# A change to a kernel

A Trainium2 kernel in Tile for eight cores. Each change is traced through the code before it is run; then its result is given, and at the end why.

## The inputs

From the reference program:

~~~python
kernel_name = 'mk_macaron_d1_jaxref_r8_9aa959'
~~~

The reference program's inputs, by name, type and shape, before any split over the cores:

~~~text
L0_attn_x: bfloat16 [8, 512, 128]
L0_attn_w_q: bfloat16 [128, 128]
L0_attn_w_k: bfloat16 [128, 32]
L0_attn_w_v: bfloat16 [128, 32]
L0_attn_w_o: bfloat16 [128, 128]
L0_ffn_ln1_w: bfloat16 [128]
L0_ffn_ln1_b: bfloat16 [128]
L0_ffn_w_qkv: bfloat16 [128, 384]
L0_ffn_w_proj: bfloat16 [128, 128]
L0_ffn_ln2_w: bfloat16 [128]
L0_ffn_ln2_b: bfloat16 [128]
L0_ffn_gate_w: bfloat16 [128, 8]
L0_ffn_gate_b: bfloat16 [8]
L0_ffn_w1: bfloat16 [8, 128, 512]
L0_ffn_w2: bfloat16 [8, 512, 128]
~~~

## The kernel

This version passes the check below.

~~~python
import numpy as np
from concourse import mybir, bass
from concourse.mybir import AluOpType as A, ActivationFunctionType as F
S, D, NT = 512, 128, 4
NE, HID = 8, 512
EPS = 1e-5
F32, F16, B16 = mybir.dt.float32, mybir.dt.float16, mybir.dt.bfloat16
SCALE = 1.0 / np.sqrt(8.0)
SHIFT = 50.0
NB, WB = 2, 3
RLO, RHI = 1e-30, 1e30
def input_shard_spec():
    return {"L0_attn_x": (("core_a", "core_b", "hbm"), None, None)}
def _consts():
    c = np.zeros((128, 132 + 1024), np.float32)
    c[:, :128] = np.eye(128)
    p = np.arange(128)
    for j in range(4):
        c[:, 128 + j] = (p % 32) // 8 == j
    pos = (4 * np.arange(128)[None, :] + np.arange(4)[:, None]).reshape(-1).astype(np.float64)
    inv = 1.0 / 10000.0 ** (np.arange(4) * 2.0 / 8)
    fr = pos[None, :] * inv[p % 4][:, None]
    c[:, 132:644] = np.cos(fr)
    c[:, 644:1156] = np.sin(fr)
    return c.astype(np.float16)
def kernel(tc, ins, outs):
    nc = tc.nc
    V, G, T, SC = nc.vector, nc.gpsimd, nc.tensor, nc.scalar
    PS = bass.MemoryType.PSUM
    ctab = nc.inline_tensor(_consts(), name="ctab")
    x_in = ins["L0_attn_x"]
    with tc.tile_pool(name="const", bufs=1) as cp, tc.tile_pool(name="work", bufs=3) as wp, \
         tc.tile_pool(name="pexp", bufs=20) as pp, tc.tile_pool(name="small", bufs=4) as sp, \
         tc.tile_pool(name="ps_s", bufs=NB, space=PS) as pss, \
         tc.tile_pool(name="ps_m", bufs=1, space=PS) as psm:
        Q1, Q2 = nc.sync, nc.scalar
        xb = cp.tile([128, NT, D], B16, name="xb")
        Q1.dma_start(out=xb[:], in_=x_in[0].rearrange("(p t) d -> p t d", t=NT))
        cst = cp.tile([128, 132], F16, name="cst")
        Q2.dma_start(out=cst[:], in_=ctab[:, 0:132])
        wqkv = cp.tile([128, 384], B16, name="wqkv")
        Q2.dma_start(out=wqkv[:], in_=ins["L0_ffn_w_qkv"][:, :])
        def col(q, name):
            t = cp.tile([128, 1], B16, name=name + "_c")
            q.dma_start(out=t[:], in_=ins[name][:].rearrange("(p o) -> p o", o=1))
            return t
        ln1w, ln1b = col(Q1, "L0_ffn_ln1_w"), col(Q1, "L0_ffn_ln1_b")
        ln2w, ln2b = col(Q1, "L0_ffn_ln2_w"), col(Q1, "L0_ffn_ln2_b")
        wproj = cp.tile([128, D], B16, name="wproj")
        Q1.dma_start(out=wproj[:], in_=ins["L0_ffn_w_proj"][:, :])
        gw = cp.tile([128, NE], B16, name="gw")
        Q1.dma_start(out=gw[:], in_=ins["L0_ffn_gate_w"][:, :])
        gb = cp.tile([1, NE], B16, name="gb")
        Q1.dma_start(out=gb[:], in_=ins["L0_ffn_gate_b"][:].rearrange("(o e) -> o e", o=1))
        w1 = cp.tile([128, NE, HID], B16, name="w1")
        w2 = cp.tile([128, NE, 4, D], B16, name="w2")
        Q1.dma_start(out=w1[:], in_=ins["L0_ffn_w1"].rearrange("e d h -> d e h"))
        Q1.dma_start(out=w2[:], in_=ins["L0_ffn_w2"].rearrange("e (p c) d -> p e c d", c=4))
        awq = cp.tile([128, 128], B16, name="awq")
        awk = cp.tile([128, 32], B16, name="awk")
        awv = cp.tile([128, 32], B16, name="awv")
        awo = cp.tile([128, 128], B16, name="awo")
        rope = cp.tile([128, 1024], F16, name="rope")
        Q1.dma_start(out=awq[:], in_=ins["L0_attn_w_q"][:, :])
        Q1.dma_start(out=awk[:], in_=ins["L0_attn_w_k"][:, :])
        Q1.dma_start(out=awv[:], in_=ins["L0_attn_w_v"][:, :])
        Q1.dma_start(out=awo[:], in_=ins["L0_attn_w_o"][:, :])
        Q1.dma_start(out=rope[:], in_=ctab[:, 132:1156])
        ident = cst[:, 0:128]
        maskj = cst[:, 128:132]
        cosT, sinT = rope[:, 0:512], rope[:, 512:1024]
        neghalf = cp.tile([128, 2], F32, name="neghalf")
        V.memset(neghalf[:], -0.5)
        zero16 = cp.tile([128, 512], F16, name="zero16")
        V.memset(zero16[:], 0.0)
        iota8 = cp.tile([128, NE], F32, name="iota8")
        for e in range(NE):
            V.memset(iota8[:, e : e + 1], float(e))
        m2 = [psm.tile([128, 512], F32, name=f"m{k}") for k in range(2)]
        for w_ in range(14):
            T.matmul(m2[1][:], lhsT=zero16[:, 0:128], rhs=zero16[:], start=True, stop=True)
        ones1 = cp.tile([1, 128], F16, name="ones1")
        V.memset(ones1[:], 1.0)
        ln1w32 = cp.tile([128, 1], F32, name="ln1w32")
        V.tensor_copy(out=ln1w32[:], in_=ln1w[:])
        ln2w32 = cp.tile([128, 1], F32, name="ln2w32")
        G.tensor_copy(out=ln2w32[:], in_=ln2w[:])
        ln2b32 = cp.tile([128, 1], F32, name="ln2b32")
        G.tensor_copy(out=ln2b32[:], in_=ln2b[:])
        wf = cp.tile([128, 384], F16, name="wf")
        V.tensor_scalar(out=wf[:], in0=wqkv[:], scalar1=ln1w32[:], scalar2=None, op0=A.mult)
        bqp = m2[0][:]
        T.matmul(bqp[:, 0:1], lhsT=wqkv[:, 0:128], rhs=ln1b[:], start=True, stop=True)
        T.matmul(bqp[:, 128:256], lhsT=ln1b[:].to_broadcast([128, 128]), rhs=wqkv[:, 256:384], start=True, stop=True)
        bq = cp.tile([128, 1], F32, name="bq")
        V.tensor_copy(out=bq[:], in_=bqp[:, 0:1])
        bv = cp.tile([128, 128], F32, name="bv")
        V.tensor_copy(out=bv[:], in_=bqp[:, 128:256])
        ob = cp.tile([128, NT, D], B16, name="ob")
        rcs = cp.tile([128, 3, NT, 16], F32, name="rcs")
        wk_r = cp.tile([128, 4, 4, 8], B16, name="wk_r")
        wqs = cp.tile([128, 16, 2, 4], B16, name="wqs")
        wks = cp.tile([128, 4, 4, 2, 4], B16, name="wks")
        kv4 = awk[:].rearrange("p (g c) -> p g c", g=4)
        for j in range(4):
            G.tensor_copy(out=wk_r[:, :, j, :], in_=kv4)
        q4 = awq[:].rearrange("p (h u c) -> p h u c", h=16, u=2)
        G.tensor_scalar(out=wqs[:, :, 0, :], in0=q4[:, :, 1, :], scalar1=-1.0, scalar2=0.0, op0=A.mult, op1=A.add)
        G.tensor_copy(out=wqs[:, :, 1, :], in_=q4[:, :, 0, :])
        k4 = awk[:].rearrange("p (g u c) -> p g u c", g=4, u=2)
        for j in range(4):
            G.tensor_scalar(out=wks[:, :, j, 0, :], in0=k4[:, :, 1, :], scalar1=-1.0, scalar2=0.0, op0=A.mult, op1=A.add)
            G.tensor_copy(out=wks[:, :, j, 1, :], in_=k4[:, :, 0, :])
        wk_r2 = wk_r[:].rearrange("p g j c -> p (g j c)")
        wqs2 = wqs[:].rearrange("p h u c -> p (h u c)")
        wks2 = wks[:].rearrange("p g j u c -> p (g j u c)")
        class Att:
            pass
        atts = []
        for i in range(3):
            a = Att()
            a.q = cp.tile([128, NT, 128], F16, name=f"q{i}")
            a.k = cp.tile([128, 4, NT, 128], F16, name=f"k{i}")
            a.nv = 4 if i == 1 else 16
            a.v = cp.tile([128, NT, a.nv, 10], F16, name=f"v{i}")
            G.memset(a.v[:].bitcast(F32)[:, :, :, 4:5], 0.0)
            G.memset(a.v[:, :, :, 8:9], 1.0)
            a.ffn = i != 1
            a.shift = SHIFT if a.ffn else 0.0
            a.res = {}
            a.idx = i
            atts.append(a)
        class Model:
            pe = act = dve = 0.0
            slots = [0.0, 0.0]
            sbuf = [0.0] * NB
            acc = [0.0, 0.0, 0.0]
            next_ps = None
            cal = []
            steal = False
            suffix = ""
            cols = {4: 4000}
            light = False
            pend = []
            cur = None
            lastg = 3
            nsb = 0
        M = Model()
        INF = 1e9
        TICK, T0, WARM = 3.413, 16.4, 3060
        def warm():
            return M.cols.get(int((M.pe + T0) / TICK) - 1, 0) >= WARM
        def pe_add(cost, cols, k=1.62):
            f = 1.0 if warm() else k
            n = int((M.pe + T0) / TICK)
            M.cols[n] = M.cols.get(n, 0) + cols
            M.pe += cost * f
            return cost * f
        def ring():
            k = M.nsb % NB
            M.nsb += 1
            t_, M.sbuf[k] = M.sbuf[k], INF
            return ("s", k, pss.tile([128, WB, 4, 128], F32, tag="s", name="ps"), t_)
        def alloc():
            k = min(range(2), key=lambda j: M.slots[j])
            if M.slots[k] > M.pe + 0.03 and M.steal:
                sl = M.next_ps or (ring() if M.sbuf[M.nsb % NB] <= M.pe + 0.03 else None)
                if sl is not None:
                    M.next_ps = None
                    return sl
            M.slots[k] = INF
            return ("m", k)
        def release(sl, at):
            (M.slots if sl[0] == "m" else M.sbuf)[sl[1]] = at
        def book(base, dur):
            at = base
            M.cal = [c for c in M.cal if c[1] > M.pe - 1.0]
            if dur > 0.0:
                for b0, b1 in M.cal:
                    if at + dur <= b0:
                        break
                    at = max(at, b1)
                M.cal = sorted(M.cal + [(at, at + dur)])
            return at
        class Chain:
            def __init__(self, gen, key, ready, prio):
                self.gen, self.key, self.ready, self.prio = gen, key, ready, prio
                self.need, self.kind, self.npe, self.n = 0, "pe", 0.3, 0
        def stats(src, double, w, k, mvs):
            st = sp.tile([128, 6], F32, tag="st")
            V.bn_stats(out=st[:], in_=src)
            V.bn_aggr(out=mvs, in_=st[:])
            V.tensor_scalar(out=w[:, k : k + 1], in0=mvs[:, 1:2], scalar1=EPS, scalar2=None, op0=A.add)
            if double:
                V.tensor_scalar(out=w[:, k + 1 : k + 2], in0=mvs[:, 1:2], scalar1=1.0 + EPS, scalar2=EPS * EPS, op0=A.mult, op1=A.add)
        def rsqrt(src, double):
            n = 2 if double else 1
            mv = sp.tile([128, 2], F32, tag="mv")
            w = sp.tile([128, 2], F32, tag="w")
            stats(src, double, w, 0, mv)
            rs = sp.tile([128, 2], F32, tag="rs")
            G.tensor_tensor(out=rs[:, 0:n], in0=w[:, 0:n], in1=neghalf[:, 0:n], op=A.pow)
            return mv[:], rs[:]
        def norm(src, mv, rs, k):
            xh = wp.tile([128, 128], F16, tag="xh", bufs=5)
            V.tensor_scalar(out=xh[:], in0=src, scalar1=mv[:, 0:1], scalar2=rs[:, k : k + 1], op0=A.subtract, op1=A.mult)
            return xh
        def mt(k, n=None):
            ap = m2[k[1]][:] if k[0] == "m" else k[2][:, 0].rearrange("p j q -> p (j q)")
            return ap if n is None else ap[:, 0 : n * 128].rearrange("p (a q) -> p a q", a=n)
        def evac(out, src, dur, scale=None, bias=None):
            if M.steal:
                SC.activation(out=out, in_=src, func=F.Identity, scale=1.0 if scale is None else scale, bias=0.0 if bias is None else bias)
                M.act = max(M.act, M.pe + 0.3) + dur
                return 0.0
            if scale is None and bias is None:
                V.tensor_copy(out=out, in_=src)
            elif scale is None:
                V.tensor_scalar(out=out, in0=src, scalar1=bias, scalar2=None, op0=A.add)
            else:
                V.tensor_scalar(out=out, in0=src, scalar1=scale, scalar2=bias, op0=A.mult, op1=A.add)
            return dur
        def trans(xh, k):
            pt = mt(k).bitcast(F16)
            T.transpose(pt[:, 0:128], xh[:], ident)
            return pt
        def qkv(a, t, src, mv, rs, head):
            xh = norm(src, mv, rs, 1 if a.ffn else 0)
            av = None
            if a.ffn:
                av = wp.tile([128, 128], F32, tag="av", bufs=5)
                G.tensor_scalar(out=av[:], in0=src, scalar1=mv[:, 0:1], scalar2=rs[:, 0:1], op0=A.subtract, op1=A.mult)
            a.res[t] = (src, av)
            yield head[0], head[1], head[2], head[3], 1, "pe", 0.15
            sl = alloc()
            pt = trans(xh, sl)
            xT = wp.tile([128, 128], F16, tag="xT")
            d_ = evac(xT[:], pt[:, 0:128], 0.2)
            yield 0.1, d_, 0.55, [sl], 1, "pe", 0.25
            sl = alloc()
            pq = mt(sl, 4)
            mk = maskj.unsqueeze(2).to_broadcast([128, 4, 128])
            if a.ffn:
                T.matmul(pq[:, 1], lhsT=wf[:, 128:256], rhs=xT[:], start=True, stop=True)
                T.matmul(pq[:, 0], lhsT=wf[:, 0:128], rhs=xT[:], start=True, stop=True)
                T.matmul(pq[:, 2], lhsT=xT[:], rhs=wf[:, 256:384], start=True, stop=True)
                if t == 0 and a.idx == 0:
                    SC.activation(out=a.q[:, t], in_=pq[:, 0], func=F.Identity, bias=bq[:], scale=1.0)
                else:
                    evac(a.q[:, t], pq[:, 0], 0.25, bias=bq[:])
                V.tensor_tensor(out=a.k[:, :, t], in0=pq[:, 1:2].to_broadcast([128, 4, 128]), in1=mk, op=A.mult)
                V.tensor_tensor(out=a.v[:, t, :, 0:8], in0=pq[:, 2].rearrange("p (h c) -> p h c", h=16), in1=bv[:].rearrange("p (h c) -> p h c", h=16), op=A.add)
                yield 0.3, 1.05, 1.2, [sl], 0, "end", 0
            else:
                cs = cosT[:, t * 128 : t * 128 + 128]
                sn = sinT[:, t * 128 : t * 128 + 128]
                kr = wp.tile([128, 128], F16, tag="kr")
                for n_, w_ in enumerate((awq[:], wqs2, wk_r2, wks2)):
                    T.matmul(pq[:, n_], lhsT=w_, rhs=xT[:], start=True, stop=True)
                c1 = wp.tile([128, 2, 128], F32, tag="c1")
                c2 = wp.tile([128, 2, 128], F32, tag="c2")
                p4 = pq.rearrange("p (a b) q -> p a b q", b=2)
                V.tensor_tensor(out=c1[:], in0=p4[:, :, 0], in1=cs.unsqueeze(1).to_broadcast([128, 2, 128]), op=A.mult)
                V.tensor_tensor(out=c2[:], in0=p4[:, :, 1], in1=sn.unsqueeze(1).to_broadcast([128, 2, 128]), op=A.mult)
                V.tensor_tensor(out=kr[:], in0=c1[:, 1], in1=c2[:, 1], op=A.add)
                V.tensor_tensor(out=a.q[:, t], in0=c1[:, 0], in1=c2[:, 0], op=A.add)
                V.tensor_tensor(out=a.k[:, :, t], in0=kr[:].unsqueeze(1).to_broadcast([128, 4, 128]), in1=mk, op=A.mult)
                yield 0.4, 1.4, 0.3, [sl], 1, "pe", 0.1
                sl = alloc()
                pv_ = mt(sl)[:, 0:32].rearrange("p (h c) -> p h c", h=4)
                T.matmul(mt(sl)[:, 0:32], lhsT=xT[:], rhs=awv[:], start=True, stop=True)
                V.tensor_copy(out=a.v[:, t, :, 0:8], in_=pv_)
                yield 0.05, 0.1, 1.6, [sl], 0, "end", 0
        def scores(a, units):
            sl = M.next_ps or ring()
            M.next_ps = None
            for j in range(4):
                for b, (t, kt, g) in enumerate(units):
                    T.matmul(sl[2][:, b, j], lhsT=a.k[32 * g : 32 * g + 32, j, kt], rhs=a.q[32 * g : 32 * g + 32, t], start=True, stop=True)
            return sl
        def expo(a, ps, n):
            pe = pp.tile([128, WB, 4, 128], B16, tag="pe")
            SC.activation(out=pe[:, 0:n], in_=ps[:, 0:n], func=F.Exp, bias=-a.shift, scale=SCALE)
            return pe
        def post(i, t):
            a = atts[i]
            src, av = a.res[t]
            sl = alloc()
            acc = mt(sl)[:, 0:144].rearrange("p (h c) -> p h c", h=16)
            for n_ in range(4):
                kt, pes, _ = done[i, t][n_]
                for h in range(16):
                    T.matmul(acc[:, h], lhsT=pes[h // 4][:, h % 4], rhs=a.v[:, kt, h if a.ffn else h // 4, 0:9],
                             start=n_ == 0 and h == 0, stop=n_ == 3 and h == 15, skip_group_check=True)
                M.light = True
                if n_ < 3:
                    yield 0.27, 0.0, ("at", done[i, t][n_ + 1][2]), [], 0, "pe", 0.3
            rc = rcs[:, i, t]
            V.reciprocal(out=rc, in_=acc[:, :, 8])
            y16 = wp.tile([128, 128], F16, tag="y16")
            V.tensor_tensor(out=y16[:].rearrange("p (h c) -> p h c", h=16), in0=acc[:, :, 0:8],
                            in1=rc.unsqueeze(2).to_broadcast([128, 16, 8]), op=A.mult)
            yield 0.3, 0.4, 0.95, [sl], 1, "pe", 0.15
            sl = alloc()
            py = trans(y16, sl)
            yT = wp.tile([128, 128], F16, tag="yT")
            d_ = evac(yT[:], py[:, 0:128], 0.2)
            yield 0.1, d_, 0.55, [sl], 1, "pe", 0.15
            sl = alloc()
            z = mt(sl)
            T.matmul(z[:, 0:128], lhsT=yT[:], rhs=(wproj if a.ffn else awo)[:], start=True, stop=True)
            rn = cp.tile([128, 128], F32, name=f"rn{i}_{t}{M.suffix}")
            last = [0.1, 1.0, 2.6, [sl]]
            if a.ffn:
                f = wp.tile([128, 128], F32, tag="f")
                V.tensor_tensor(out=f[:], in0=z[:, 0:128], in1=av[:], op=A.add)
                mv, rs = rsqrt(f[:], False)
                xh = norm(f[:], mv, rs, 0)
                hf_ = wp.tile([128, 128], F32, tag="hf")
                G.tensor_scalar(out=hf_[:], in0=f[:], scalar1=0.5, scalar2=0.0, op0=A.mult, op1=A.add)
                base = wp.tile([128, 128], F32, tag="base", bufs=4)
                G.tensor_tensor(out=base[:], in0=hf_[:], in1=src, op=A.add)
                yield 0.1, 0.9, 2.5, [sl], 1, "pe", 0.15
                sl = alloc()
                pt = trans(xh, sl)
                xg = wp.tile([128, 1, 128], F16, tag="xg", bufs=4)
                d_ = evac(xg[:, 0], pt[:, 0:128], 0.25, scale=ln2w32[:], bias=ln2b32[:])
                yield 0.1, d_, 0.65, [sl], 1, "pe", 0.15
                sl = alloc()
                pg = mt(sl)
                T.matmul(pg[:, 0:8], lhsT=xg[:, 0], rhs=gw[:], start=True, stop=False)
                T.matmul(pg[:, 0:8], lhsT=ones1[:], rhs=gb[:], start=False, stop=True)
                mx = sp.tile([128, 8], F32, tag="mx")
                ix = sp.tile([128, 8], mybir.dt.uint32, tag="ix")
                V.max(out=mx[:], in_=pg[:, 0:8])
                V.max_index(out=ix[:], in_max=mx[:], in_values=pg[:, 0:8])
                oh = sp.tile([128, 8], F16, tag="oh")
                V.tensor_tensor(out=oh[:], in0=iota8[:], in1=ix[:, 0:1].to_broadcast([128, 8]), op=A.is_equal)
                oq = sp.tile([128, 8], F32, tag="oq")
                G.tensor_scalar(out=oq[:], in0=oh[:], scalar1=0.25, scalar2=0.0, op0=A.mult, op1=A.add)
                yield 0.1, 0.3, 1.0, [sl], 1, "pe", 0.3
                xe = wp.tile([128, NE, 128], F16, tag="xe")
                for hf in range(2):
                    sl = alloc()
                    pm = mt(sl, 4)
                    for e in range(4):
                        T.matmul(pm[:, e], lhsT=oh[:, 4 * hf + e : 4 * hf + e + 1].to_broadcast([128, 128]), rhs=ident, start=True, stop=True)
                    V.tensor_tensor(out=xe[:, 4 * hf : 4 * hf + 4], in0=pm, in1=xg[:].to_broadcast([128, 4, 128]), op=A.mult)
                    yield 0.3, 0.6, 0.2 if hf == 0 else 1.0, [sl], 1, "pe", 0.28 if hf == 0 else 0.27
                hs = wp.tile([128, 4, 128], F16, tag="hs")
                h2 = wp.tile([128, 4, 128], F16, tag="h2")
                for c2_ in range(2):
                    sl = alloc()
                    ph = mt(sl, 2)
                    for cc_ in range(2):
                        c = 2 * c2_ + cc_
                        for e in range(NE):
                            T.matmul(ph[:, cc_], lhsT=w1[:, e, c::4], rhs=xe[:, e], start=e == 0, stop=e == NE - 1)
                            if e == 3 or (e == 7 and cc_ == 0):
                                yield 0.27, 0.0, 0.0, [], 0, "pe", 0.27
                    hs_, h2_ = hs[:, 2 * c2_ : 2 * c2_ + 2], h2[:, 2 * c2_ : 2 * c2_ + 2]
                    d_ = evac(hs_, ph, 0.33)
                    release(sl, M.pe + 1.0)
                    V.tensor_tensor(out=h2_, in0=hs_, in1=hs_, op=A.mult)
                    G.tensor_scalar(out=h2_, in0=h2_, scalar1=0.044715, scalar2=1.0, op0=A.mult, op1=A.add)
                    G.tensor_tensor(out=h2_, in0=h2_, in1=hs_, op=A.mult)
                    if c2_ == 0:
                        yield 0.27, 0.2 + d_, 0.0, [], 1, "pe", 0.27
                yield 0.27, 0.2 + d_, 2.1, [], 0, "act", 0.52
                th = wp.tile([128, 512], F16, tag="th")
                SC.activation(out=th[:], in_=h2[:].rearrange("p c q -> p (c q)"), func=F.Tanh, scale=0.7978845608028654)
                gl = wp.tile([128, 4, 128], F16, tag="gl")
                V.scalar_tensor_tensor(out=gl[:].rearrange("p c q -> p (c q)"), in0=th[:], scalar=1.0, in1=hs[:].rearrange("p c q -> p (c q)"), op0=A.add, op1=A.mult)
                yield 0.52, 0.6, 0.95, [], 1, "pe", 0.27
                ym = wp.tile([128, NE, 128], F16, tag="ym")
                for hf in range(2):
                    sl = alloc()
                    py2 = mt(sl, 4)
                    for c in range(4):
                        T.matmul(py2, lhsT=gl[:, c], rhs=w2[:, 4 * hf : 4 * hf + 4, c, :], start=c == 0, stop=c == 3)
                        if c < 3:
                            yield 0.27, 0.0, 0.0, [], 0, "pe", 0.27
                    V.tensor_tensor(out=ym[:, 4 * hf : 4 * hf + 4], in0=py2, in1=oq[:, 4 * hf : 4 * hf + 4].unsqueeze(2).to_broadcast([128, 4, 128]), op=A.mult)
                    yield 0.27, 0.6, 0.0 if hf == 0 else 1.0, [sl], 1, "pe", 0.27 if hf == 0 else 0.55
                sl = alloc()
                for e in range(NE):
                    T.matmul(mt(sl)[:, 0:128], lhsT=ident, rhs=ym[:, e], start=e == 0, stop=e == NE - 1)
                V.tensor_tensor(out=rn[:] if i < 2 else ob[:, t], in0=mt(sl)[:, 0:128], in1=base[:], op=A.add)
                last = [0.55, 0.8, 2.4, [sl]]
            else:
                V.tensor_tensor(out=rn[:], in0=z[:, 0:128], in1=src, op=A.add)
            if i < 2:
                mv, rs = rsqrt(rn[:], atts[i + 1].ffn)
                yield from qkv(atts[i + 1], t, rn[:], mv, rs, last)
            else:
                yield last[0], last[1], last[2], last[3], 0, "end", 0
        mask32 = cp.tile([128, 4], F32, name="mask32")
        V.tensor_copy(out=mask32[:], in_=maskj)
        rdy = {}
        chains = []
        todo = {i: [(t, kt) for t in range(4) for kt in range(4)] for i in range(3)}
        done = {(i, t): [] for i in range(3) for t in range(4)}
        every = [cp.tile([128, 8, D], B16, name=f"every{t}") for t in range(NT)]
        coll = []
        checked = []
        def opened(co, dst):
            if not co:
                cm = tc.collective(replica_groups=[list(range(8))], shared_outs=[e_[:] for e_ in dst], sems=len(dst))
                co.extend([cm, cm.__enter__()])
        def send(t):
            cc = coll[1]
            inc = cc.remote_dma_broadcast_einops(every[t][:], ob[:, t], remote_sem=cc.sems[t], repeat="R p f -> S p R f")
            cc.wait_inc(cc.sems[t], inc, acquire=[every[t][:]])
            nc.sync.dma_start(out=outs[0].rearrange("r (p t) d -> p r t d", t=NT)[:, :, t], in_=every[t][:])
        def run(ch):
            kind = ch.kind
            ready = ch.ready
            ch.n += 1
            try:
                cost, dve, lat, rel, need, nkind, npe = next(ch.gen)
            except StopIteration:
                chains.remove(ch)
                return
            if kind == "act":
                st = max(M.act, ready)
                M.act = st + cost
                base = M.act + 0.2
            else:
                pe_add(cost, 144 if M.light else cost * 1900)
                M.light = False
                base = M.pe + 0.25
            d0 = book(base, dve)
            M.dve = d0 + dve
            for s_ in rel:
                release(s_, d0 + dve + 0.15)
            ch.ready = max(M.pe, lat[1]) if isinstance(lat, tuple) else d0 + lat - 0.25
            ch.need, ch.kind, ch.npe = need, nkind, npe
            if nkind == "end":
                rdy[ch.key] = ch.ready
                chains.remove(ch)
                for _ in ch.gen:
                    pass
                if ch.key[0] == 3:
                    send(ch.key[1])
        ones32 = cp.tile([128, 1], F16, name="ones32")
        V.memset(ones32[:], 1.0)
        flag = cp.tile([1, 1], mybir.dt.int32, name="flag")
        fmine = cp.tile([128, 2], B16, name="fmine")
        fall = cp.tile([128, 8, 2], B16, name="fall")
        def guard():
            n = 3 * NT * 16
            r2 = rcs[:].rearrange("p i t h -> p (i t h)")
            lo = wp.tile([128, n], F16, tag="lo")
            cnt = sp.tile([128, 1], F32, tag="cnt")
            c16 = sp.tile([128, 1], F16, tag="c16")
            V.tensor_scalar(out=lo[:], in0=r2, scalar1=RLO, scalar2=None, op0=A.is_ge)
            V.scalar_tensor_tensor(out=lo[:], in0=r2, scalar=RHI, in1=lo[:], op0=A.is_le, op1=A.mult)
            V.reduce_sum(out=cnt[:], in_=lo[:], axis=mybir.AxisListType.X)
            V.tensor_copy(out=c16[:], in_=cnt[:])
            yield 0.0, 1.0, 1.0, [], 1, "pe", 0.05
            sl = alloc()
            T.matmul(mt(sl)[:, 0:1], lhsT=c16[:].to_broadcast([128, 128]), rhs=ones32[:], start=True, stop=True)
            V.tensor_scalar(out=fmine[:], in0=mt(sl)[:, 0:1].to_broadcast([128, 2]), scalar1=float(128 * n) - 0.5, scalar2=None, op0=A.is_lt)
            yield 0.03, 0.1, 0.5, [sl], 0, "end", 0
            opened(coll, every + [fall])
            cc = coll[1]
            inc = cc.remote_dma_broadcast_einops(fall[:], fmine[:], remote_sem=cc.sems[NT], repeat="R p f -> S p R f")
            cc.wait_inc(cc.sems[NT], inc, acquire=[fall[:]])
            V.reduce_max(out=flag[:], in_=fall[0:1].rearrange("p r f -> p (r f)"), axis=mybir.AxisListType.X)
        def exact():
            M.steal, M.suffix = False, "x"
            M.slots = [0.0, 0.0]
            M.next_ps = None
            def drain(gen):
                for y_ in gen:
                    for s_ in y_[3]:
                        release(s_, 0.0)
            for t in range(NT):
                drain(qkv(atts[0], t, xb[:, t], mv4[:, t], rs4[:, t], (0.0, 0.0, 0.0, [])))
            for i in range(3):
                a = atts[i]
                for t in range(NT):
                    px = [[pp.tile([128, WB, 4, 128], B16, tag="pe", name="pe") for _ in range(2)] for _ in range(NT)]
                    pes = [[px[kt][g // 2][:, g % 2] for g in range(4)] for kt in range(NT)]
                    for h in range(16):
                        g, j = h // 4, h % 4
                        T.matmul(m2[0][:], lhsT=a.q[32 * g : 32 * g + 32, t], rhs=a.k[32 * g : 32 * g + 32, j], start=True, stop=True)
                        mx = sp.tile([128, 1], F32, tag="rmax")
                        V.reduce_max(out=mx[:], in_=m2[0][:], axis=mybir.AxisListType.X)
                        nm = sp.tile([128, 1], F32, tag="nmax")
                        V.tensor_scalar(out=nm[:], in0=mx[:], scalar1=-SCALE, scalar2=None, op0=A.mult)
                        ex = wp.tile([128, 512], F16, tag="ex")
                        SC.activation(out=ex[:], in_=m2[0][:], func=F.Exp, bias=nm[:], scale=SCALE)
                        pt = m2[1][:].bitcast(F16)
                        for kt in range(NT):
                            T.transpose(pt[:, kt * 128 : kt * 128 + 128], ex[:, kt * 128 : kt * 128 + 128], ident)
                        for kt in range(NT):
                            V.tensor_copy(out=pes[kt][g][:, j], in_=pt[:, kt * 128 : kt * 128 + 128])
                    done[i, t] = [(kt, pes[kt], 0.0) for kt in range(NT)]
                    drain(post(i, t))
        def run_act(limit):
            for ch in sorted(chains, key=lambda c: c.ready):
                if ch.kind == "act" and ch.ready <= limit:
                    run(ch)
        def filler(gap):
            n = int(min(gap, 4.0) / (0.14 if warm() else 0.215))
            if M.next_ps is None and M.sbuf[M.nsb % NB] <= M.pe:
                M.next_ps = ring()
            if M.next_ps is not None:
                dst = M.next_ps[2][:, 0, 0:2].rearrange("p j q -> p (j q)")
            else:
                k = min(range(2), key=lambda j: M.slots[j])
                if M.slots[k] > M.pe:
                    return
                dst = m2[k][:, 0:256]
            for _ in range(n):
                T.matmul(dst, lhsT=zero16[:, 0:128], rhs=zero16[:, 0:256], start=True, stop=True)
                pe_add(0.14, 256, 1.55)
        def pick():
            best = None
            for i in range(3):
                for t, kt in todo[i]:
                    if (i, t) in rdy and (i, kt) in rdy:
                        tt = max(rdy[i, t], rdy[i, kt])
                        key = (max(tt - M.pe, 0.0), i, t, kt)
                        if best is None or key < best[0]:
                            best = (key, i, t, kt, tt)
            return best
        with tc.manual_schedule(engines={mybir.EngineType.PE, mybir.EngineType.Activation}):
            mv4 = cp.tile([128, NT, 2], F32, name="mv4")
            w4 = cp.tile([128, NT, 2], F32, name="w4")
            rs4 = cp.tile([128, NT, 2], F32, name="rs4")
            for t in range(NT):
                stats(xb[:, t], True, w4[:, t], 0, mv4[:, t])
            G.tensor_tensor(out=rs4[:], in0=w4[:], in1=neghalf[:, 0:1].unsqueeze(2).to_broadcast([128, NT, 2]), op=A.pow)
            for t in range(NT):
                ch = Chain(qkv(atts[0], t, xb[:, t], mv4[:, t], rs4[:, t], (0.0, 0.23, 0.6, [])), (0, t), 0.0, t)
                chains.append(ch)
                run(ch)
            while chains or any(todo.values()) or M.pend:
                if not checked and not any(todo.values()) and not M.pend and all(c.key[0] == 3 and c.n >= 4 for c in chains):
                    checked.append(1)
                    ch = Chain(guard(), (9, 0), 0.0, -1)
                    chains.append(ch)
                    run(ch)
                now = M.pe
                sc_t = INF
                best = pick()
                if M.pend or best is not None:
                    sc_t = max(0.0 if M.pend else best[4], 0.0 if M.next_ps else M.sbuf[M.nsb % NB])
                if sc_t <= now + 0.02:
                    units = []
                    while len(units) < WB and (M.pend or best is not None):
                        if not M.pend:
                            _, i, t, kt, tt = best
                            if tt > now + 0.02 or (units and i != M.cur[0]):
                                break
                            todo[i].remove((t, kt))
                            M.cur = (i, t)
                            ent = [kt, [None] * 4, INF]
                            done[i, t].append(ent)
                            M.pend = [(t, kt, (M.lastg + 1 + g) % 4, ent) for g in range(4)]
                            best = pick()
                        units.append(M.pend.pop(0))
                        M.lastg = units[-1][2]
                    a = atts[M.cur[0]]
                    n = len(units)
                    _, sk, ps, _ = scores(a, [u[:3] for u in units])
                    pe_add(0.38, 128 * n, 1.45)
                    st = max(M.act, M.pe + 0.2)
                    run_act(st + 0.05)
                    st = max(M.act, M.pe + 0.2)
                    pe = expo(a, ps, n)
                    M.act = st + 0.052 + 0.426 * n
                    M.sbuf[sk] = M.act + 0.17
                    for b, (t, kt, g, ent) in enumerate(units):
                        ent[1][g] = pe[:, b]
                        if all(e_ is not None for e_ in ent[1]):
                            ent[2] = M.act + 0.2
                            if len(done[a.idx, t]) == 4 and all(e_[2] < INF for e_ in done[a.idx, t]):
                                ch = Chain(post(a.idx, t), (a.idx + 1, t), done[a.idx, t][0][2], a.idx * 4 + t)
                                ch.need, ch.npe = 1, 0.3
                                chains.append(ch)
                    continue
                run_act(now)
                hit = False
                M.steal = not M.pend and (best is None or best[4] > now + 1.2) and M.act < now + 0.6
                nxt = sc_t
                for ch in sorted(chains, key=lambda c: (c.key[0] == 3, -c.key[1] if c.key[0] == 3 and not any(todo.values()) else c.prio)):
                    if ch.kind != "pe":
                        nxt = min(nxt, max(ch.ready, now + 0.05))
                        continue
                    fr = min(M.slots) if ch.need else 0.0
                    if M.steal and ch.need:
                        fr = 0.0 if M.next_ps else min(fr, M.sbuf[M.nsb % NB])
                    r = max(ch.ready, fr)
                    if r <= now + 0.02 and (now + ch.npe * (1.0 if warm() else 1.62) <= sc_t + 0.35):
                        run(ch)
                        hit = True
                        break
                    nxt = min(nxt, max(r, now + 0.05))
                if hit:
                    continue
                if nxt - now > 0.15:
                    filler(nxt - now)
                M.pe = max(nxt, now + 0.02, M.pe)
        coll[0].__exit__(None, None, None)
        bad = nc.values_load(flag[0:1, 0:1], min_val=0, max_val=1)
        with tc.If(bad != 0):
            exact()
            coll.clear()
            opened(coll, every)
            for t in range(NT):
                send(t)
            coll[0].__exit__(None, None, None)
~~~

## The check

Each version is built for the chip and then run in the instruction-level simulator with its race detector on. The run must end, and the outputs must be finite and agree with the reference within bounds. A version can fail by a data race, a semaphore race, a deadlock, NaN or inf, wrong values, a read of memory that it has not written, or a refusal by the build. The simulator fills memory that was never written with NaN and refuses most reads of bytes that still belong to an earlier tile. Tile gives a tile its slot at its first write; tiles of one tag take their slots in the order in which the code first writes them, while other ready work may be reordered; a deadlock over slots is found when the kernel is built.

## Change 1, to the kernel above

~~~diff
--- before.py
+++ after.py
@@ -142,9 +142,12 @@
             cols = {4: 4000}
             light = False
             pend = []
+            lent = []
             cur = None
             lastg = 3
             nsb = 0
+        class Lent:
+            pass
         M = Model()
         INF = 1e9
         TICK, T0, WARM = 3.413, 16.4, 3060
@@ -161,17 +164,45 @@
             M.nsb += 1
             t_, M.sbuf[k] = M.sbuf[k], INF
             return ("s", k, pss.tile([128, WB, 4, 128], F32, tag="s", name="ps"), t_)
+        def lend():
+            for o in M.lent:
+                for b in range(WB):
+                    if o.times[b] <= M.pe + 0.03:
+                        return o, b
+            return None
+        def lendable():
+            return bool(M.next_ps) or M.sbuf[M.nsb % NB] <= M.pe + 0.03
+        def extra():
+            return min([INF] + [t_ for o in M.lent for t_ in o.times] + [0.0 if M.next_ps else M.sbuf[M.nsb % NB]])
         def alloc():
             k = min(range(2), key=lambda j: M.slots[j])
             if M.slots[k] > M.pe + 0.03 and M.steal:
-                sl = M.next_ps or (ring() if M.sbuf[M.nsb % NB] <= M.pe + 0.03 else None)
-                if sl is not None:
+                got = lend()
+                if got is None and lendable():
+                    o = Lent()
+                    o.k, o.tile, o.times = None, M.next_ps or ring(), [0.0] * WB
+                    o.k = o.tile[1]
                     M.next_ps = None
-                    return sl
+                    M.lent.append(o)
+                    got = o, 0
+                if got is not None:
+                    got[0].times[got[1]] = INF
+                    return ("r", got[0], got[1])
             M.slots[k] = INF
             return ("m", k)
         def release(sl, at):
-            (M.slots if sl[0] == "m" else M.sbuf)[sl[1]] = at
+            if sl[0] == "m":
+                M.slots[sl[1]] = at
+                return
+            o = sl[1]
+            o.times[sl[2]] = at
+            if o not in M.lent and max(o.times) < INF:
+                M.sbuf[o.k] = max(o.times)
+        def reclaim():
+            for o in M.lent:
+                if max(o.times) < INF:
+                    M.sbuf[o.k] = max(o.times)
+            M.lent = []
         def book(base, dur):
             at = base
             M.cal = [c for c in M.cal if c[1] > M.pe - 1.0]
@@ -206,7 +237,7 @@
             V.tensor_scalar(out=xh[:], in0=src, scalar1=mv[:, 0:1], scalar2=rs[:, k : k + 1], op0=A.subtract, op1=A.mult)
             return xh
         def mt(k, n=None):
-            ap = m2[k[1]][:] if k[0] == "m" else k[2][:, 0].rearrange("p j q -> p (j q)")
+            ap = m2[k[1]][:] if k[0] == "m" else k[1].tile[2][:, k[2]].rearrange("p j q -> p (j q)")
             return ap if n is None else ap[:, 0 : n * 128].rearrange("p (a q) -> p a q", a=n)
         def evac(out, src, dur, scale=None, bias=None):
             if M.steal:
@@ -503,10 +534,13 @@
                 if ch.kind == "act" and ch.ready <= limit:
                     run(ch)
         def filler(gap):
+            got = lend() if M.steal else None
             n = int(min(gap, 4.0) / (0.14 if warm() else 0.215))
-            if M.next_ps is None and M.sbuf[M.nsb % NB] <= M.pe:
+            if got is None and M.next_ps is None and M.sbuf[M.nsb % NB] <= M.pe:
                 M.next_ps = ring()
-            if M.next_ps is not None:
+            if got is not None:
+                dst = got[0].tile[2][:, got[1], 0:2].rearrange("p j q -> p (j q)")
+            elif M.next_ps is not None:
                 dst = M.next_ps[2][:, 0, 0:2].rearrange("p j q -> p (j q)")
             else:
                 k = min(range(2), key=lambda j: M.slots[j])
@@ -584,15 +618,17 @@
                     continue
                 run_act(now)
                 hit = False
-                M.steal = not M.pend and (best is None or best[4] > now + 1.2) and M.act < now + 0.6
+                M.steal = bool(not M.pend) and (best is None or best[4] > now + 1.2) and M.act < now + 0.6
+                if not M.steal and M.lent:
+                    reclaim()
                 nxt = sc_t
-                for ch in sorted(chains, key=lambda c: (c.key[0] == 3, -c.key[1] if c.key[0] == 3 and not any(todo.values()) else c.prio)):
+                for ch in sorted(chains, key=lambda c: (c.key[0] == 3, c.n if c.key[0] == 3 and not any(todo.values()) and not M.pend else 0, c.prio)):
                     if ch.kind != "pe":
                         nxt = min(nxt, max(ch.ready, now + 0.05))
                         continue
                     fr = min(M.slots) if ch.need else 0.0
                     if M.steal and ch.need:
-                        fr = 0.0 if M.next_ps else min(fr, M.sbuf[M.nsb % NB])
+                        fr = min(fr, extra())
                     r = max(ch.ready, fr)
                     if r <= now + 0.02 and (now + ch.npe * (1.0 if warm() else 1.62) <= sc_t + 0.35):
                         run(ch)
~~~

### Trace

1. Hunks in order.
 - `Model.lent`, `class Lent`: a Python list and record only.
 - `lend`, `lendable`, `extra`, `alloc`, `release`, `reclaim`: the three banks of a stolen tag-"s" PSUM tile become three separate places with their own `times`.
 - `mt`: indexes bank `k[2]` of the lent tile instead of bank 0.
 - `filler`: may write dummy matmuls into a lent bank.
 - Main loop: `reclaim()` when `M.steal` falls, a new sort key for `(3,t)` chains, `fr = min(fr, extra())`.
 No semaphore, DMA, SBUF tile or shape is altered.

2. PSUM space. A ring tile is `[128, WB, 4, 128]` F32: 3 × 2048 B, three banks. NB=2 gives six banks, m0 and m1 two more, eight in all, as before. `tile[2][:, b]` is 512 F32, exactly one bank, so each `("r", o, b)` is bank-aligned. One matmul output stays within one bank.

3. Indexing. `ring()` returns `("s", k, tile, t_)`, so `o.tile[2]` is the tile and `o.tile[1]` is k. `M.next_ps or ring()` is evaluated before `M.next_ps = None`, so the tuple is kept. `mt(sl).bitcast(F16)` acts on a contiguous view as before, at an offset of b × 512 words. The first bytes a transpose uses are F16 0..127 of that bank, and `evac` reads the same ones.

4. Does an accumulation in one lent bank lose bits to another chain? `acc` sets `start` only at `n_ == 0 and h == 0`. The Trainium skill's PSUM page says such a matmul clears bits over its own 2 KiB bank and written quadrants only. Another chain holds a different b. `filler` uses `lend()`, which skips a bank whose time is INF, and `alloc` sets `times[b] = INF` until release. The open `acc` is therefore untouched through its three yields.

5. Can tile n+2 take the slot of lent tile n while n is still to be used in PE order? `ring()` sets `M.sbuf[k] = INF`. While lent, nothing lowers it. `scores` runs only if `sc_t <= now + 0.02`, and `sc_t` contains `M.sbuf[M.nsb % NB]` unless `next_ps` exists. `filler` and `lendable` test the same entry. First trip: n=0, k=0 is lent, nsb=1; scores may take k=1; then nsb=2 points to INF until reclaim.

6. `reclaim()` with a held bank: `max(o.times) < INF` is false, so sbuf stays INF, and the list is emptied. The later `release` sees `o not in M.lent` and all three finite, and sets sbuf. Two held banks: the first release still finds the other INF and does nothing; the second sets it. All finite at reclaim: set there, and no chain still has the bank. Slot reuse thus follows the last use in program order.

7. The scores branch `continue`s before `reclaim`. Can stale `M.lent` hurt? The lent k remains INF, so at worst the next scores wait. `M.pend` makes steal False at the next non-score pass, and reclaim follows.

8. Can `nxt` stay INF, making `M.pe` 1e9, at which INF entries look free? It needs no chains, a non-empty `best` or `M.pend`, and a lent tile at `nsb % NB`. At the start the four qkv ends are booked about 1.05 apart, and (0,0) becomes ready near the first end; steal falls and reclaim precedes the last chain. Later, the four `post` chains of layer 0 are spaced by about 7 µs of exponentials (16 units × 0.43), and pairs among t=0..2 still keep ACT busy when t=3 ends. The state is not reached by these estimates.

9. `alloc` fallback. If no place is free it takes m_k regardless. `run` reaches an `alloc` only when `r <= now + 0.02`, with `fr` from slots, lent times or sbuf; `lend` and `lendable` accept up to pe + 0.03 at the same `M.pe`. With steal False, `fr` is `min(M.slots)` only. Each `alloc` in the generators follows a yield with need 1, except the first in `post`, for which `ch.need` is set to 1 when its chain is made. The two views agree.

10. Is `coll` opened before the first `send`? `send` uses `coll[1]`; `opened` runs after the guard's end yield. The guard starts once all `(3,t)` chains have n ≥ 4. Chains 0..2 start about 1.7 apart, chain 3 about 7 later, so roughly 10 after chain 0; four steps and the guard add 3 to 4. Chain 0's latencies sum to around 18 before PE contention. The new key runs the lowest n first, which helps t=3 and leaves the leader last. The guard key `(False, 0, -1)` precedes them.

11. SBUF slots under the new order. `xe`, `hs`, `h2`, `ym` have bufs=3 while four chains are live. Would D's `xe`, the fourth, be needed on PE before A's last `w1` matmul? PE order is manual, so that would be a cycle. When the todo empties A is already in or near its `w1` steps, having had prio order until then, and D still has about 6 of latency before `xe` (0.95, 0.55, 2.5, 0.65, 1.0 plus its starts). B and C catch up to A and then share; equal n falls back to `prio`, A first. A's remaining part of eight 0.27 steps should fit, but the margin is not large because D, with lowest n, wins whenever ready. This cannot be settled exactly without running the model's clock.

12. `xT` with bufs=3 at the start: chain 3's evacuation waits for chain 0's qkv matmuls. Those go to m1, chain 1's earlier bank, whose time is then the least; no bank of chain 3 is needed first, so ACT and PE proceed.

13. `exact()` sets `M.steal = False` and resets `M.slots`; `alloc` then gives only "m" places, and `release` handles them. Leftover `M.lent` is never consulted there.

14. New operands: DVE and ACT read PSUM and PE writes it; no GpSimd touches a lent bank. Every read region is written by the matmuls between the same `alloc` and the read. Tile orders the accesses across engines, including filler writes after readers.

15. Weighing. No certain fault was found. The riskiest new access is a lent bank used while the ring moves on, closed by `if o not in M.lent and max(o.times) < INF`. The residual risk is a build-time slot deadlock over `xe` or `hs` from the balanced order in step 11. The forecast is a pass, with a deadlock as the likeliest alternative.

Verdict before the run: it passes the check (chance of passing: 64 in 100).

### Result

The version deadlocked.

~~~text
concourse.bass_interp.DeadlockException: Deadlock detected!
Tile ym_3294 (needed by I-3299, InstTensorTensor from kernel.py::414) is waiting for a slot of tag 'ym' (without tag= or offset=, a tile's tag is its name) of pool 'work' (bufs=3); all of that tag's slots are held by ym_3261, ym_3263, ym_3287.
If the tiles on a line above must be live at the same time, raise bufs= for their tag or give some of them another tag.
Core 0, ins I-3301, InstMatmult from kernel.py::411 deadlocked waiting for instruction I-3299, InstTensorTensor from kernel.py::414 to complete in instruction I-3301
Core 0, ins I-3302, InstMatmult from kernel.py::411 deadlocked waiting for instruction I-3301, InstMatmult from kernel.py::411 to start in instruction I-3302
Core 0, ins I-3303, InstMatmult from kernel.py::411 deadlocked waiting for instruction I-3299, InstTensorTensor from kernel.py::414 to complete in instruction I-3303
Core 0, ins I-3303, InstMatmult from kernel.py::411 deadlocked waiting for instruction I-3302, InstMatmult from kernel.py::411 to start in instruction I-3303
Core 0, ins I-3306, InstMatmult from kernel.py::411 deadlocked waiting for instruction I-3303, InstMatmu
~~~

## Trying a fix

Step 11 named this: four live chains, three work slots. `ym_3294` waits while `ym_3261`, `ym_3263` and `ym_3287` hold all three; matmul I-3301 waits for its write I-3299. The message is cut. Four work slots cure `ym` and its sibling tags, keeping the new order.

~~~diff
--- before.py
+++ after.py
@@ -30,5 +30,5 @@
     ctab = nc.inline_tensor(_consts(), name="ctab")
     x_in = ins["L0_attn_x"]
-    with tc.tile_pool(name="const", bufs=1) as cp, tc.tile_pool(name="work", bufs=3) as wp, \
+    with tc.tile_pool(name="const", bufs=1) as cp, tc.tile_pool(name="work", bufs=4) as wp, \
          tc.tile_pool(name="pexp", bufs=20) as pp, tc.tile_pool(name="small", bufs=4) as sp, \
          tc.tile_pool(name="ps_s", bufs=NB, space=PS) as pss, \
~~~

At most four post chains are live, since the next layer needs all four earlier ones ended. Each holds one tile of `xe`, `hs`, `h2`, `th`, `gl` and `ym`, so four slots break the wait. The pool grows by about 13.4 KiB per partition, to roughly 186 KiB in all against about 208 usable. The remaining risk is a second ordering fault or race in the lent PSUM banks, which this deadlock hid. Chance of passing: 86 in 100.

The patched version passed the check.

The pass confirms that a fourth slot in pool `work` cures the deadlock, with the bank lending and the new sort key kept whole. No run tested the sort key or the lent banks alone, and the patched version was not run on a chip. The patch adds no order; it gives up about 13.4 KiB of SBUF per partition. The feared second fault did not show. Tags with their own `bufs=`, such as `xh`, are unchanged.

## Why change 1 failed

A tag's slot is reused only after its holder is released, as the message shows. `tc.manual_schedule` fixes the PE order, so a release by an `ident` matmul placed behind the waiting group never comes. Before the change, `bufs=3` passed under the key `-c.key[1]`, which took the highest tile number first, where the new key takes the lowest `c.n` and so tends to level the chains. The lent banks also let more chains advance at once, and no run shows which of the two made the order that deadlocked.

On a chip. The build stops while the instructions are being ordered, so no program exists and nothing reaches a chip.

The trace in hindsight. Step 11 put the right question, with the right mechanism, and named "`xe`, `hs`, `h2`, `ym`", but then tested only "Would D's `xe`, the fourth, be needed on PE before A's last `w1` matmul?". It let D's remaining latency of about 6 before `xe` stand for the later tags too.

The printed code lets that lag shrink. Before `ym` a leader waits at `yield 0.27, 0.2 + d_, 2.1, [], 0, "act", 0.52` and then 0.95 more, while the lowest `c.n` takes the PE. `ym` is then held across five yields until its `ident` matmuls. Counting those yields for four chains of nearly equal `n` against `bufs=3` shows the danger.

Step 15 repeated the error by placing the residual risk on "`xe` or `hs`". The bank-lending steps 3 to 7 are not contradicted by the message or by the pass of the patched version.

To carry over. When a change makes a manually ordered PE stream advance several chains evenly, count, for every tag whose last reader is an instruction of a manually ordered stream or waits for one, how many chains can lie between first write and last read, and compare that with `bufs`. A count above `bufs` deadlocks only where every holder's release waits, directly or through other instructions, for one placed behind the instruction that needs the new tile. Test each such tag, the latest ones included, because chains that start apart may have drawn level by then.
